# Filler matmuls on the tensor engine around the waits of the second layer (layer-norm, transposes of x1, attention row)

A Trainium2 kernel in raw Bass, reviewed for correctness before it was run.

## The reference

~~~python
import numpy as np
import jax
import jax.numpy as jnp
def _softmax(x, axis=-1):
    return jax.nn.softmax(x, axis=axis)
def _gelu(x):
    return jax.nn.gelu(x, approximate=True)
def _silu(x):
    return jax.nn.silu(x)
def _sigmoid(x):
    return jax.nn.sigmoid(x)
def _layernorm(x, axis=-1, eps=1e-05):
    m = jnp.mean(x, axis=axis, keepdims=True)
    v = jnp.var(x, axis=axis, keepdims=True)
    return (x - m) / jnp.sqrt(v + eps)
def _scatter_add(tgt, idx, src, axis=0):
    return tgt.at[idx].add(src)
def _segment_sum(src, seg, n):
    return jax.ops.segment_sum(src, seg, n)
kernel_name = 'mk_gnn_resnorm_d2_gnn_r64_3adfcb'
def setup_inputs(seed: int=0):
    np.random.seed(seed)
    _w = jnp.asarray
    def _rec_inputs():
        import jax
        import jax.numpy as jnp
        _gk = jax.random.key(seed)
        x = -0.0003929 + 0.9999 * jax.random.normal(jax.random.fold_in(_gk, 1), (256, 1024), jnp.float32)
        src = jax.random.randint(jax.random.fold_in(_gk, 2), (8192,), 0, 256, jnp.int32)
        dst = jax.random.randint(jax.random.fold_in(_gk, 3), (8192,), 0, 256, jnp.int32)
        _o = jnp.argsort(dst, stable=True)
        src = src[_o]
        dst = dst[_o]
        return (x, src, dst)
    x, src, dst = _rec_inputs()
    def _L0_gnn_setup():
        import jax, jax.numpy as jnp
        import numpy as np
        NH, NO = (64, 192)
        N = NH + NO
        E_HH, E_OO, E_HO = (128, 640, 256)
        E = E_HH + E_OO + E_HO
        D = 1024
        key = jax.random.key(seed)
        ks = jax.random.split(key, 12)
        w = lambda k, s: jax.random.normal(k, s, jnp.float32) * 0.02
        return {'n_f': jax.random.normal(ks[0], (N, D), jnp.float32), 'W_hh': w(ks[1], (2 * D, D)), 'b_hh': jnp.zeros((D,), jnp.float32), 'W_oo': w(ks[2], (2 * D, D)), 'b_oo': jnp.zeros((D,), jnp.float32), 'W_ho': w(ks[3], (2 * D, D)), 'b_ho': jnp.zeros((D,), jnp.float32), 'W_a': w(ks[4], (D, 1)), 'b_a': jnp.zeros((1,), jnp.float32), 'W_hn': w(ks[5], (2 * D, D)), 'b_hn': jnp.zeros((D,), jnp.float32), 'W_on': w(ks[6], (2 * D, D)), 'b_on': jnp.zeros((D,), jnp.float32), 'edge_src': jax.random.randint(ks[7], (E,), 0, N, jnp.int32), 'edge_dst': jax.random.randint(ks[8], (E,), 0, N, jnp.int32)}
    _L0_gnn_all = _L0_gnn_setup()
    _L0_gnn_in = {k: v for k, v in _L0_gnn_all.items() if k in ('W_hh', 'b_hh', 'W_oo', 'b_oo', 'W_ho', 'b_ho', 'W_a', 'b_a', 'W_hn', 'b_hn', 'W_on', 'b_on')}
    del _L0_gnn_all
    def _L1_gnn_setup():
        import jax, jax.numpy as jnp
        import numpy as np
        NEG_SLOPE = 0.1
        EPS = 1e-05
        key = jax.random.key(seed)
        k1, k2, k3, k4, k5 = jax.random.split(key, 5)
        N, E, DIN, DOUT = (10000, 2500, 1024, 1024)
        x = jax.random.normal(k1, (N, DIN), dtype=jnp.float32)
        W = jax.random.normal(k2, (DIN, DOUT), dtype=jnp.float32) * 0.02
        a = jax.random.normal(k3, (1, 2 * DOUT), dtype=jnp.float32) * 0.02
        src = jax.random.randint(k4, (E,), 0, N, dtype=jnp.int64)
        dst = jax.random.randint(k5, (E,), 0, N, dtype=jnp.int64)
        return {'x': x, 'W': W, 'a': a, 'src': src, 'dst': dst}
    _L1_gnn_all = _L1_gnn_setup()
    _L1_gnn_in = {k: v for k, v in _L1_gnn_all.items() if k in ('W', 'a')}
    del _L1_gnn_all
    return {'x': x, 'src': src, 'dst': dst, 'L0_gnn_W_hh': _L0_gnn_in['W_hh'], 'L0_gnn_b_hh': _L0_gnn_in['b_hh'], 'L0_gnn_W_oo': _L0_gnn_in['W_oo'], 'L0_gnn_b_oo': _L0_gnn_in['b_oo'], 'L0_gnn_W_ho': _L0_gnn_in['W_ho'], 'L0_gnn_b_ho': _L0_gnn_in['b_ho'], 'L0_gnn_W_a': _L0_gnn_in['W_a'], 'L0_gnn_b_a': _L0_gnn_in['b_a'], 'L0_gnn_W_hn': _L0_gnn_in['W_hn'], 'L0_gnn_b_hn': _L0_gnn_in['b_hn'], 'L0_gnn_W_on': _L0_gnn_in['W_on'], 'L0_gnn_b_on': _L0_gnn_in['b_on'], 'L1_gnn_W': _L1_gnn_in['W'], 'L1_gnn_a': _L1_gnn_in['a']}
def reference(x, src, dst, L0_gnn_W_hh, L0_gnn_b_hh, L0_gnn_W_oo, L0_gnn_b_oo, L0_gnn_W_ho, L0_gnn_b_ho, L0_gnn_W_a, L0_gnn_b_a, L0_gnn_W_hn, L0_gnn_b_hn, L0_gnn_W_on, L0_gnn_b_on, L1_gnn_W, L1_gnn_a):
    import jax
    import jax.numpy as jnp
    def _L0_gnn_ref(n_f, W_hh, b_hh, W_oo, b_oo, W_ho, b_ho, W_a, b_a, W_hn, b_hn, W_on, b_on, edge_src, edge_dst):
        import jax, jax.numpy as jnp
        import numpy as np
        NH, NO = (64, 192)
        N = NH + NO
        E_HH, E_OO, E_HO = (128, 640, 256)
        E = E_HH + E_OO + E_HO
        D = 1024
        feat = jnp.concatenate([n_f[edge_src], n_f[edge_dst]], axis=1)
        e_hh = jax.nn.relu(feat[:E_HH] @ W_hh + b_hh)
        e_oo = jax.nn.relu(feat[E_HH:E_HH + E_OO] @ W_oo + b_oo)
        e_ho = jax.nn.relu(feat[E_HH + E_OO:] @ W_ho + b_ho)
        e_f = jnp.concatenate([e_hh, e_oo, e_ho], axis=0)
        logit = (e_f @ W_a + b_a)[:, 0]
        m = jax.lax.stop_gradient(jax.ops.segment_max(logit, edge_dst, num_segments=N))
        ex = jnp.exp(logit - m[edge_dst])
        den = jax.ops.segment_sum(ex, edge_dst, num_segments=N)
        alpha = ex / den[edge_dst]
        z_f = jax.ops.segment_sum(alpha[:, None] * n_f[edge_src], edge_dst, num_segments=N)
        nf2 = jnp.concatenate([n_f, z_f], axis=1)
        h_new = jax.nn.relu(nf2[:NH] @ W_hn + b_hn)
        o_new = jax.nn.relu(nf2[NH:] @ W_on + b_on)
        return jnp.concatenate([h_new, o_new], axis=0)
    def _L1_gnn_ref(x, W, a, src, dst):
        import jax, jax.numpy as jnp
        import numpy as np
        NEG_SLOPE = 0.1
        EPS = 1e-05
        N = x.shape[0]
        d = W.shape[1]
        h = x @ W
        a_l, a_r = (a[0, :d], a[0, d:])
        al = h @ a_l
        ar = h @ a_r
        e = jnp.exp(-jax.nn.leaky_relu(al[src] + ar[dst], negative_slope=NEG_SLOPE))
        rowsum = jax.ops.segment_sum(e, src, num_segments=N)
        h_prime = jax.ops.segment_sum(e[:, None] * h[dst], src, num_segments=N)
        h_prime = h_prime / (rowsum[:, None] + EPS)
        return jax.nn.elu(h_prime)
    x = _layernorm(x + _L0_gnn_ref(x, L0_gnn_W_hh, L0_gnn_b_hh, L0_gnn_W_oo, L0_gnn_b_oo, L0_gnn_W_ho, L0_gnn_b_ho, L0_gnn_W_a, L0_gnn_b_a, L0_gnn_W_hn, L0_gnn_b_hn, L0_gnn_W_on, L0_gnn_b_on, src, dst), axis=-1)
    x = _layernorm(x + _L1_gnn_ref(x, L1_gnn_W, L1_gnn_a, src, dst), axis=-1)
    return x
_drawn_inputs = setup_inputs
def setup_inputs(seed=0):
    import zlib
    import numpy as np
    out = dict(_drawn_inputs(seed))
    spreads = {'L0_gnn_b_hh': (0.0, 2.0),
     'L0_gnn_b_oo': (0.0, 2.0),
     'L0_gnn_b_ho': (0.0, 0.8),
     'L0_gnn_b_hn': (0.0, 0.1),
     'L0_gnn_b_on': (0.0, 0.1)}
    factors = {'L0_gnn_W_hh': 8.0, 'L0_gnn_W_oo': 8.0, 'L0_gnn_W_ho': 2.998, 'L0_gnn_W_a': 2.766}
    for name, (base, spread) in spreads.items():
        noise = np.random.default_rng([zlib.crc32(name.encode()), seed]).standard_normal(out[name].shape)
        drawn = base * np.exp(spread * noise) if base else spread * noise
        out[name] = jnp.asarray(drawn.astype(out[name].dtype))
    for name, factor in factors.items():
        out[name] = (out[name] * factor).astype(out[name].dtype)
    return out
~~~

## The kernel before

This version passed the check below.

Parts that the change does not touch are left out, as marked.

~~~python
from contextlib import ExitStack
import concourse.bass as bass
from concourse import mybir
P = 128
N = 256
D = 1024
E = 8192
NH = 64
E_HH, E_OO = 128, 640
E_ST = E_HH + E_OO
E_HO = E - E_ST
JH = E_HO // P
JS = JH // 2
JO = E_OO // P
Q = 64
NC = (N // Q) ** 2
U = 4
NT = -(-(JH + NC - 1) // 2) * 2
LAG = 4
NG = 3
NR = 4
KC = D // P
NS = 4
NB = 4
SLOPE, EPS_L1, EPS_LN = 0.1, 1e-5, 1e-5
BIG = 3.0e38
# ... lines 27 to 31 left out
ALU = mybir.AluOpType
ACT = mybir.ActivationFunctionType
AX = mybir.AxisListType.X
def gnn_two_layers(nc, x, src, dst, W_hh, b_hh, W_oo, b_oo, W_ho, b_ho, W_a, b_a, W_hn, b_hn, W_on, b_on,
                   L1_W, L1_a, out):
    ctx = ExitStack()
    with ctx:
        def sb(name, shape, dt=F32, stack=ctx):
            return stack.enter_context(nc.sbuf_tensor(name, shape, dt))
        def sem(name):
            return ctx.enter_context(nc.semaphore(name))
        x_nat = sb("x_nat", [P, 2, D])
        xT_hi = sb("xT_hi", [P, KC, N], F32R)
        xT_lo = sb("xT_lo", [P, KC, N], F32R)
        W_raw = sb("W_raw", [P, NS, 2, D])
        W_hi = sb("W_hi", [P, NB, D], F32R)
        W_lo = sb("W_lo", [P, NB, D], F32R)
        wa_bc = sb("wa_bc", [P, D])
# ... lines 50 to 132 left out
        PT = sb("PT", [P, 2, N], F32, last)
# ... lines 134 to 146 left out
        tab_dram = [nc.dram_tensor(f"table{k}_scratch", [N, D], F32, kind="Internal").ap() for k in range(2)]
        key_dram = nc.dram_tensor("key_rows_scratch", [2, NT, P], U8, kind="Internal").ap()
        ps = ctx.enter_context(nc.psum_tensor("ps", [P, 4096], F32))
# ... lines 150 to 152 left out
        def row_of(t):
            return rows[:, t - 1, :] if t <= NR else last_rows[:]
        def bank(b):
            return ps[:, b * 512:(b + 1) * 512]
        x_in = [sem(f"x_in{k}") for k in range(2)]
# ... lines 158 to 209 left out
        END = {"ooA": 8, "ooB": 16, "hoA": 30, "hh": 40, "hoB": 48, "hn": 76, "upd": 80, "h1": 88}
        UX = END["hoB"] + 2 * NB
        def by_pool(n):
            if n < END["hoB"]:
                return False
            if n < UX:
                return True
            return n % 4 == 3 and n < END["upd"]
        def split(n):
# ... lines 219 to 227 left out
        PE_STAGES = ["xT0", "xT1", "totals", "x_rowsT", "perm0", "perm1", "keysT", "hoB_0", "hoB_1", "PT", "zT0", "zT1", "q1",
                     "x1T0", "x1T1", "h_0", "h_1", "albc", "hp0", "sums", "hp1", "hp2"]
        ACT_STAGES = ["xT0", "xT1", "hh_x", "ooB_out", "C_hh", "C_oo", "L_oo", "L_hh", "counts", "parts", "soft0", "soft1", "zT0", "both0", "zT1",
                      "both1", "q0_low", "q1_low", "sd0", "x1T0", "sd1", "x1T1", "h1_0", "h1_1",
                      "exp0", "exp1", "h_relu0", "h_exp0", "h_exp1", "h_relu1", "h_exp2", "h_relu2", "sd2", "sd3", "out3"]
        DVE_STAGES = ["xT0", "xT1", "tot", "totals", "columns", "ooA_out", "placed0", "placed1", "keys", "key_u8", "hoA_b",
                      "hoA_lo", "hoB_lo", "maxima", "P", "PT", "parts", "zT0",
                      "zT1", "mean0", "x1_0", "mean1", "x1T0", "x1_1", "x1T1", "dots0", "al", "dots1", "lr0", "lr1", "ET0", "ET1",
                      "row_sums", "mean2", "mean3", "out0", "scale3", "out1"]
        def pe_at(s):
# ... lines 238 to 244 left out
        def _(sp):
# ... lines 246 to 249 left out
            for n, (name, W, k) in enumerate(stream):
                if n >= NS:
# ... lines 252 to 254 left out
                    else:
                        sp.wait_ge(lo_made, lo_count(last_of, False))
                    if lo_count(last_of, True):
                        sp.wait_ge(lo_pool, lo_count(last_of, True))
                sp.dma_start(W_raw[:, n % NS, :, :], W[k * P:(k + 2) * P, :].rearrange("(i p) d -> p i d", p=P)) \
                  .then_inc(w_in[n % NS], 16)
# ... lines 261 to 274 left out
        def _(pool):
# ... lines 276 to 280 left out
            ga = nc.gpsimd
            exact = dict(allow_small_or_imprecise_dtypes=True)
            ga.memset(eps_ln[:], EPS_LN).then_inc(eps_made, 1)
            link(ga.memset(ident[:], 0.0))
# ... lines 285 to 305 left out
            def lows(a, b):
                for n in range(a, b):
                    if by_pool(n):
                        pool.wait_ge(hi_made, hi_count(n))
                        ga.tensor_tensor(W_lo[:, ring(n), :], W_raw[:, n // 2 % NS, n % 2, :],
                                         W_hi[:, ring(n), :].bitcast(F32), ALU.subtract).then_inc(lo_pool, 1)
            def fetch_sources(t):
                pool.indirect_dma_start(row_of(t), None, tab_dram[0], bass.IndirectOffsetOnAxis(st_col[:, 0, t:t + 1], 0)) \
# ... lines 314 to 339 left out
            for q in range(2):
                for i, part in enumerate((xT_hi, xT_lo) if q == 0 else (xT_lo, xT_hi)):
                    ga.tensor_copy(x_both[:, :, q, i, :], part[:, :, q * Q:(q + 1) * Q]).then_inc(both_made, 1)
            for t in range(NT):
# ... lines 344 to 355 left out
        def _(act):
# ... lines 357 to 364 left out
            def high(n):
                act.wait_ge(w_in[n // 2 % NS], 16 * (n // 2 // NS + 1))
                if n >= NB:
                    act.wait_ge(chunk_used, before_in_ring(n) + 1)
                sa.copy(W_hi[:, ring(n), :], W_raw[:, n // 2 % NS, n % 2, :]).then_inc(hi_made, 1)
            def highs(a, b):
                for n in range(a + NB, min(b + NB, len(chunks))):
                    high(n)
            def x_high(k):
                act.wait_ge(pe_step, pe_at(f"xT{k}"))
                sa.copy(flat(xT_hi, 4 * k, 4 * k + 4), G0[:, k * D:(k + 1) * D]).then_inc(act_step, 1)
            def places(k):
                own = slice(k * Q, (k + 1) * Q)
# ... lines 378 to 422 left out
            def take(T, kind, b):
                sa.copy(T[:, kind, :, :].rearrange("p h n -> p (h n)"), bank(b)).then_inc(act_step, 1)
            act.wait_ge(counted, 1)
            take(S_cnt, 0, 2)
# ... lines 427 to 521 left out
            def x1_high(h):
                act.wait_ge(pe_step, pe_at(f"x1T{h}"))
                sa.copy(xT_hi[:, :, h * P:(h + 1) * P], G0[:, h * D:(h + 1) * D].rearrange("p (c n) -> p c n", n=P)) \
                    .then_inc(act_step, 1)
            warm_up(ACT.Sqrt, 0)
# ... lines 527 to 530 left out
            highs(END["hn"], END["hn"] + 2)
            act.wait_ge(dve_step, dve_at("mean0"))
            deviation(0, x1[:, 0, :])
            root(0, 1)
# ... lines 535 to 573 left out
        def _(dve):
# ... lines 575 to 585 left out
            def low(n):
                if not by_pool(n):
                    dve.wait_ge(hi_made, hi_count(n))
                    v.tensor_tensor(W_lo[:, ring(n), :], W_raw[:, n // 2 % NS, n % 2, :],
                                    W_hi[:, ring(n), :].bitcast(F32), ALU.subtract).then_inc(lo_made, 1)
            def lows(a, b):
                for n in range(a, b):
                    low(n)
            def x_low(k):
                own = (4 * k, 4 * k + 4)
                dve.wait_ge(act_step, act_at(f"xT{k}"))
                link(v.tensor_tensor(flat(xT_lo, *own), G0[:, k * D:(k + 1) * D], flat(xT_hi, *own).bitcast(F32),
                                     ALU.subtract))
                stage(f"xT{k}")
# ... lines 600 to 633 left out
            dve.wait_ge(pe_step, pe_at("totals"))
            link(v.tensor_copy(totals[:].rearrange("p a c -> p (a c)"), bank(0)[:, 0:2 * NC]))
            stage("totals")
            low(5)
# ... lines 638 to 747 left out
            dve.wait_ge(pe_step, pe_at("perm1"))
            link(v.tensor_copy(key_col[:].rearrange("p k t -> p (k t)"), bank(2)[:, 0:2 * NT]))
            link(v.tensor_copy(keys[:, :, 0:2], key_col[:].rearrange("p k t -> p t k")))
            stage("keys")
            dve.wait_ge(pe_step, pe_at("keysT"))
            link(v.tensor_copy(key_u8[:].rearrange("t k m -> t (k m)"), bank(3)[0:NT, 0:2 * P]))
            stage("key_u8")
            low(28)
# ... lines 756 to 819 left out
            dve.wait_ge(pe_step, pe_at("PT"))
            link(v.tensor_copy(PT[:].rearrange("p h n -> p (h n)"), bank(0)))
            stage("PT")
            lows(UX, UX + NB)
# ... lines 824 to 851 left out
            def x1_low(h):
                dve.wait_ge(act_step, act_at(f"x1T{h}"))
                own = slice(h * P, (h + 1) * P)
                link(v.tensor_tensor(xT_lo[:, :, own], G0[:, h * D:(h + 1) * D].rearrange("p (c n) -> p c n", n=P),
                                     xT_hi[:, :, own].bitcast(F32), ALU.subtract))
                stage(f"x1T{h}")
            dve.wait_ge(act_step, act_at("q0_low"))
            merge(G0[0:Q, D:2 * D], y2[0:Q, 0, :], slice(0, Q))
            dve.wait_ge(act_step, act_at("q1_low"))
            merge(G1[Q:P, 0:D], y2[Q:P, 0, :], slice(Q, P))
            mean(0, "mean0")
            low(END["upd"])
            inverse(0, "sd0")
# ... lines 865 to 937 left out
        def _(pe):
            mm = nc.tensor.matmul
            said = [0]
            def stage(ins, name):
# ... lines 942 to 944 left out
            def split_chunk(n):
                pe.wait_ge(lo_pool if by_pool(n) else lo_made, lo_count(n, by_pool(n)))
                return W_hi[:, ring(n), :], W_lo[:, ring(n), :]
            def dense(a, b, acc, hi, lo, blocks, first, end):
                for n in range(a, b):
                    W1, W0 = split_chunk(n)
                    for m in range(blocks):
                        for x_part, W_parts in ((hi, (W1, W0)), (lo, (W1,))):
                            for f in range(0, D, 512):
                                for W in W_parts:
                                    ins = mm(acc[:, m * D + f:m * D + f + 512], x_part(n - first, m), W[:, f:f + 512],
                                             start=(n == first and x_part is hi and W is W1),
                                             stop=(n == end - 1 and x_part is lo))
                    ins.then_inc(chunk_used, 1)
            def x_dense(a, b, acc, first=None, end=None):
                dense(a, b, acc, lambda c, m: xT_hi[:, c, m * P:(m + 1) * P],
                      lambda c, m: xT_lo[:, c, m * P:(m + 1) * P], 2, a if first is None else first,
                      b if end is None else end)
            def last_of_hoB():
                for m, columns in ((0, (0, 512)), (1, (0,)), (1, (512,))):
                    for n in range(END["hh"] + NB, END["hoB"]):
                        W1, W0 = split_chunk(n)
                        c = n - END["hh"]
                        for part, Ws in ((xT_hi, (W1, W0)), (xT_lo, (W1,))):
                            for f in columns:
                                for W in Ws:
                                    ins = mm(G1[:, m * D + f:m * D + f + 512], part[:, c, m * P:(m + 1) * P],
                                             W[:, f:f + 512], start=False, stop=(c == KC - 1 and part is xT_lo))
                        if columns == (512,):
                            ins.then_inc(chunk_used, 1)
                    if 0 in columns:
                        stage(ins, f"hoB_{m}")
            def open_bank(b):
                mm(bank(b), zero_b[0:1, 0:P], zero_b[0:1, :], start=True, stop=False, skip_group_check=True)
            def transpose_x(k):
                pe.wait_ge(x_in[k], 16)
                for c in range(4 * k, 4 * k + 4):
                    for h in range(2):
                        ins = nc.tensor.transpose(G0[:, c * N + h * P:c * N + (h + 1) * P],
                                                  x_nat[:, h, c * P:(c + 1) * P], ident[:])
                stage(ins, f"xT{k}")
            def hh_dense(a, b):
                for n in range(a, b):
                    row = chunks[n][1]
                    pe.wait_ge(w_in[n // 2 % NS], 16 * (n // 2 // NS + 1))
                    for f in range(0, D, 512):
                        ins = mm(G0[:, f:f + 512], hh_x[:, row // KC, row % KC, :],
                                 W_raw[:, n // 2 % NS, n % 2, f:f + 512], start=(row == 0), stop=(row == 2 * KC - 1))
                    ins.then_inc(chunk_used, 1)
            def hoA_dense(a, b):
                for n in range(a, b):
                    x_dense(n, n + 1, G1, n - chunks[n][1], n - chunks[n][1] + KC)
            def perm(s):
                pe.wait_ge(dve_step, dve_at(f"placed{s}"))
                for j in range(JS):
                    ins = mm(bank(2)[:, 0:2 * NT], pos_oh[:, :, j], tile_val[:, j, :, :].rearrange("p k t -> p (k t)"),
                             start=(s == 0 and j == 0), stop=(s == 1 and j == JS - 1), skip_group_check=True)
                stage(ins, f"perm{s}")
            def count_static(kind, tiles, b):
                for t in tiles:
                    for h in range(2):
                        ins = mm(bank(b)[:, h * N:(h + 1) * N], st_oh[:, 1, t, h * P:(h + 1) * P], st_oh[:, 0, t, :],
                                 start=(t == tiles[0] and h == 0), stop=(t == tiles[-1]), skip_group_check=True)
                ins.then_inc(counted, 1)
            def scatter_static(t, nth):
                logits = bank(0 if t == 0 else 2)
                pe.wait_ge(st_made, nth + 1)
                for h in range(2):
                    for r in range(3):
                        ins = mm(logits[:, h * N:(h + 1) * N], st_oh[:, 1, t, h * P:(h + 1) * P], st_scr[:, nth % 2, r, :],
                                 start=(t <= 1 and h == 0 and r == 0), stop=(t in (0, JO) and r == 2), skip_group_check=True)
                ins.then_inc(scattered, 1)
            pe.wait_ge(ident_made, 1)
            transpose_x(0)
            transpose_x(1)
            pe.wait_ge(dve_step, dve_at("xT0"))
            x_dense(0, 3, G1, 0, END["ooA"])
            pe.wait_ge(setup_done, 1)
            pe.wait_ge(dve_step, dve_at("tot"))
            mm(bank(0)[:, 0:NC], tri[:], tot[:], start=True, stop=True)
            stage(mm(bank(0)[:, NC:2 * NC], ones_b[:], tot[:], start=True, stop=True), "totals")
            x_dense(3, 6, G1, 0, END["ooA"])
            pe.wait_ge(x_rows_in, 32)
            pe.wait_ge(dve_step, dve_at("totals"))
            for k in range(2):
                for c in range(KC):
                    ins = nc.tensor.transpose(G0[:, (k * KC + c) * P:(k * KC + c + 1) * P],
                                              x_rows[:, k, c * P:(c + 1) * P], ident[:])
            stage(ins, "x_rowsT")
            x_dense(6, END["ooA"], G1, 0, END["ooA"])
            pe.wait_ge(act_step, act_at("hh_x"))
            x_dense(END["ooA"], END["ooB"], G0)
            pe.wait_ge(dve_step, dve_at("ooA_out"))
            hoA_dense(16, 18)
            pe.wait_ge(act_step, act_at("ooB_out"))
            perm(0)
            hh_dense(18, 20)
            hoA_dense(20, 22)
            perm(1)
            hh_dense(22, 24)
            pe.wait_ge(dve_step, dve_at("keys"))
            for k in range(2):
                ins = nc.tensor.transpose(bank(3)[0:NT, k * P:(k + 1) * P], key_col[:, k, :], ident[:])
            stage(ins, "keysT")
            pe.wait_ge(st_oh_made, 2)
            count_static(0, [0], 2)
            hoA_dense(24, 26)
            pe.wait_ge(dve_step, dve_at("key_u8"))
            count_static(1, range(1, 1 + JO), 3)
            hh_dense(26, 28)
            hoA_dense(28, 30)
            hh_dense(30, END["hh"])
            pe.wait_ge(dve_step, dve_at("hoA_lo"))
            hoB = (G1, END["hh"], END["hoB"])
            x_dense(END["hh"], END["hh"] + 1, *hoB)
            pe.wait_ge(act_step, act_at("C_hh"))
            scatter_static(1, 0)
            scatter_static(2, 1)
            x_dense(END["hh"] + 1, END["hh"] + 2, *hoB)
            scatter_static(3, 2)
            scatter_static(4, 3)
            x_dense(END["hh"] + 2, END["hh"] + 3, *hoB)
            scatter_static(5, 4)
            scatter_static(0, JO)
            x_dense(END["hh"] + 3, END["hh"] + NB, *hoB)
            last_of_hoB()
            pe.wait_ge(act_step, act_at("L_hh"))
            open_bank(0)
            open_bank(1)
            def load(t):
                return nc.values_load_multi_w_load_instructions(
                    steer[0:1, t, :], engines=(mybir.EngineType.PE,), min_val=0, max_val=3 * D,
                    skip_runtime_bounds_check_because="columns by their making")[1]
            def gather(t, sq, dq):
                pe.wait_ge(oh_made, t // 2 + 1)
                if t >= NG:
                    pe.wait_ge(reduced, t - NG + 1)
                acc = ps[:, (1 + t % NG) * D:(2 + t % NG) * D]
                for k, (tab, q) in enumerate(((A_tab, sq), (B_tab, dq))):
                    for n in range(2):
                        ins = mm(acc[:, n * 512:(n + 1) * 512], oh[:, t // 2 % 2, k, t % 2 * P:(t % 2 + 1) * P],
                                 tab[:].rearrange("p q d -> p (q d)")[:, n * 512:][:, bass.ds(q, 512)],
                                 start=(k == 0), stop=(k == 1))
                ins.then_inc(gathered, 1)
            def scatter(t, column):
                pe.wait_ge(scaled, t + 1)
                ins = mm(G0[:, bass.ds(column.with_bounds(min_val=0, max_val=15 * Q), Q)],
                         sc_l[:, t % U, :, :].rearrange("p r n -> p (r n)"), sc_r[:, t % U, :],
                         start=False, stop=False, skip_group_check=True)
                ins.then_inc(scattered, 1)
            for t in range(NT):
                of_source, of_target, column, _ = load(t)
                if t == 0:
                    pe.wait_ge(dve_step, dve_at("hoB_lo"))
                gather(t, of_source, of_target)
                if t >= LAG:
                    scatter(t - LAG, column)
            def update(a, b, parts=(0, 1)):
                for n in range(a, b):
                    name, k = chunks[n]
                    (hi, lo, both), c = ((xT_hi, xT_lo, x_both), (zT_hi, zT_lo, z_both))[k // KC], k % KC
                    W1, W0 = split_chunk(n)
                    first, final = k == 0, k == 2 * KC - 1
                    if n == END["hoB"] + 2:
                        pe.wait_ge(reduced, NT)
                    q = 0 if name == "hn" else 1
                    acc = ps[:, (2 + 2 * q) * 512:(4 + 2 * q) * 512]
                    if 0 in parts:
                        for f in range(0, D, 512):
                            for W in (W1, W0):
                                ins = mm(acc[:, f:f + 512], both[:, c, q, :, :].rearrange("p k n -> p (k n)"),
                                         W[:, f:f + 512], start=first and W is W1, stop=final and W is W0)
                        if parts == (0,) and n == END["upd"] - 1:
                            stage(ins, "q1")
                    if q == 1 and 1 in parts:
                        for part, Ws in ((hi, (W1, W0)), (lo, (W1,))):
                            for f in range(0, D, 512):
                                for W in Ws:
                                    ins = mm(G1[:, D + f:D + f + 512], part[:, c, P:N], W[:, f:f + 512],
                                             start=first and part is hi and W is W1, stop=final and part is lo)
                    if 1 in parts:
                        ins.then_inc(chunk_used, 1)
            pe.wait_ge(both_made, 4)
            pe.wait_ge(reduced, NT - (NT - 1) % NG)
            update(END["hoB"], END["hoB"] + 2)
            for t in range(NT - LAG, NT):
                scatter(t, load(t + LAG)[2])
            update(END["hoB"] + 2, UX)
            pe.wait_ge(dve_step, dve_at("P"))
            for hs in range(2):
                for hd in range(2):
                    ins = nc.tensor.transpose(bank(0)[:, hs * N + hd * P:hs * N + (hd + 1) * P],
                                              S_log[:, 0, hd, hs * P:(hs + 1) * P], ident[:])
            stage(ins, "PT")
            pe.wait_ge(dve_step, dve_at("PT"))
            for s in range(2):
                if s == 1:
                    pe.wait_ge(dve_step, dve_at("zT0"))
                for c in range(4):
                    for hs in range(2):
                        d = 4 * s + c
                        ins = mm(G0[:, c * N:(c + 1) * N], x_nat[:, hs, d * P:(d + 1) * P], PT[:, hs, :],
                                 start=(hs == 0), stop=(hs == 1))
                stage(ins, f"zT{s}")
                update(UX + 2 * s, UX + 2 * s + 2)
                if s == 1:
                    pe.wait_ge(dve_step, dve_at("parts"))
                    for acc, k, columns in ((G0[:, D:2 * D], 0, slice(Q, Q + P)), (G1[:, 0:D], 1, slice(Q, Q + P)),
                                            (G1[:, D:2 * D], 1, slice(0, P))):
                        for f in range(0, D, 512):
                            mm(acc[:, f:f + 512], pick[:, columns], bn_parts[:, k, f:f + 512], start=False, stop=False,
                               skip_group_check=True)
            update(UX + 4, 70)
            pe.wait_ge(dve_step, dve_at("zT1"))
            update(70, END["hn"])
            update(END["hn"], END["upd"], (0,))
            update(END["hn"], END["upd"], (1,))
            def transpose_x1(h):
                pe.wait_ge(dve_step, dve_at(f"x1_{h}"))
                for c in range(KC):
                    ins = nc.tensor.transpose(G0[:, h * D + c * P:h * D + (c + 1) * P], x1[:, h, c * P:(c + 1) * P],
                                              ident[:])
                stage(ins, f"x1T{h}")
            def h_chunk(n, m, columns):
                W1, W0 = split_chunk(n)
                c = n - END["upd"]
                for part, Ws in ((xT_hi, (W1, W0)), (xT_lo, (W1,))):
                    for f in columns:
                        for W in Ws:
                            ins = mm(G1[:, m * D + f:m * D + f + 512], part[:, c, m * P:(m + 1) * P], W[:, f:f + 512],
                                     start=(c == 0 and part is xT_hi and W is W1), stop=(c == KC - 1 and part is xT_lo))
                return ins
            transpose_x1(0)
            pe.wait_ge(dve_step, dve_at("x1T0"))
            for n in range(END["upd"], END["upd"] + NB):
                h_chunk(n, 0, (0, 512))
                if n == END["upd"] + 1:
                    transpose_x1(1)
            pe.wait_ge(dve_step, dve_at("x1T1"))
            for n in range(END["upd"], END["upd"] + NB):
                h_chunk(n, 1, (0, 512)).then_inc(chunk_used, 1)
            for n in range(END["upd"] + NB, END["h1"]):
                ins = h_chunk(n, 0, (0, 512))
            stage(ins, "h_0")
            for n in range(END["upd"] + NB, END["h1"]):
                ins = h_chunk(n, 1, (0,))
            stage(ins, "h_1")
            for n in range(END["upd"] + NB, END["h1"]):
                h_chunk(n, 1, (512,)).then_inc(chunk_used, 1)
            pe.wait_ge(dve_step, dve_at("al"))
            stage(mm(G0[:, 0:N], ones_f[:], y2[:, 0, 0:N], start=True, stop=True), "albc")
            def hp(hs, n, hd):
                return mm(G1[:, hs * D + n * 512:hs * D + (n + 1) * 512], PT[:, hd, hs * P:(hs + 1) * P],
                          h1[:, hd, n * 512:(n + 1) * 512], start=(hd == 0), stop=(hd == 1))
            for hd in range(2):
                pe.wait_ge(dve_step, dve_at(f"ET{hd}"))
                pe.wait_ge(act_step, act_at("h1_1"))
                for n in range(2):
                    ins = hp(0, n, hd)
            stage(ins, "hp0")
            for hs in range(2):
                for hd in range(2):
                    ins = mm(G0[:, 512 + hs * N:512 + hs * N + 1], PT[:, hd, hs * P:(hs + 1) * P], ones_f[:, 0:1],
                             start=(hd == 0), stop=(hd == 1))
            stage(ins, "sums")
            for n in range(2):
                for hd in range(2):
                    ins = hp(1, n, hd)
                stage(ins, f"hp{1 + n}")
_INS = ['x', 'src', 'dst', 'L0_gnn_W_hh', 'L0_gnn_b_hh', 'L0_gnn_W_oo', 'L0_gnn_b_oo', 'L0_gnn_W_ho', 'L0_gnn_b_ho',
        'L0_gnn_W_a', 'L0_gnn_b_a', 'L0_gnn_W_hn', 'L0_gnn_b_hn', 'L0_gnn_W_on', 'L0_gnn_b_on', 'L1_gnn_W', 'L1_gnn_a']
def kernel(**inputs):
    import numpy as _np
    import concourse.bacc as _bacc
    from concourse import mybir as _mybir
    from concourse.bass_utils import run_bass_kernel_spmd as _run
    nc = _bacc.Bacc("TRN2", target_bir_lowering=False, num_devices=1)
    arrays, args = {}, []
    for name in _INS:
        a = _np.ascontiguousarray(inputs[name])
        arrays[f"in_{name}_dram"] = a
        args.append(nc.dram_tensor(f"in_{name}_dram", a.shape, _mybir.dt.from_np(a.dtype), kind="ExternalInput").ap())
    args.append(nc.dram_tensor("out_0_dram", (N, D), F32, kind="ExternalOutput").ap())
    gnn_two_layers(nc, *args)
    r = _run(nc, [arrays], core_ids=[0])
    return r.results[0]["out_0_dram"]
~~~

## The change

The change keeps the PE array active through the waits between the end of layer 0 and the attention of layer 1, so that its clock does not drop back before the dense `h` matmuls and the `hp` matmuls. A helper `keep_busy(times)` issues matmuls on operands already in SBUF and writes the unused result to `bank(3)`, which is idle in these spans. Five or twelve of them go before and after `transpose_x1(0)`, and before and after the `albc` matmul. The first group waits for `mean0`, by which time the layer-0 results held in that bank have been taken out.

~~~diff
--- before.py
+++ after.py
@@ -1164,8 +1164,11 @@
                 for c in range(KC):
                     ins = nc.tensor.transpose(G0[:, h * D + c * P:h * D + (c + 1) * P], x1[:, h, c * P:(c + 1) * P],
                                               ident[:])
                 stage(ins, f"x1T{h}")
+            def keep_busy(times):
+                for _ in range(times):
+                    mm(bank(3), xT_hi[:, 0, P:N], W_hi[:, 0, 0:512], start=True, stop=True, skip_group_check=True)
             def h_chunk(n, m, columns):
                 W1, W0 = split_chunk(n)
                 c = n - END["upd"]
                 for part, Ws in ((xT_hi, (W1, W0)), (xT_lo, (W1,))):
@@ -1173,9 +1176,12 @@
                         for W in Ws:
                             ins = mm(G1[:, m * D + f:m * D + f + 512], part[:, c, m * P:(m + 1) * P], W[:, f:f + 512],
                                      start=(c == 0 and part is xT_hi and W is W1), stop=(c == KC - 1 and part is xT_lo))
                 return ins
+            pe.wait_ge(dve_step, dve_at("mean0"))
+            keep_busy(5)
             transpose_x1(0)
+            keep_busy(12)
             pe.wait_ge(dve_step, dve_at("x1T0"))
             for n in range(END["upd"], END["upd"] + NB):
                 h_chunk(n, 0, (0, 512))
                 if n == END["upd"] + 1:
@@ -1190,10 +1196,12 @@
                 ins = h_chunk(n, 1, (0,))
             stage(ins, "h_1")
             for n in range(END["upd"] + NB, END["h1"]):
                 h_chunk(n, 1, (512,)).then_inc(chunk_used, 1)
+            keep_busy(5)
             pe.wait_ge(dve_step, dve_at("al"))
             stage(mm(G0[:, 0:N], ones_f[:], y2[:, 0, 0:N], start=True, stop=True), "albc")
+            keep_busy(12)
             def hp(hs, n, hd):
                 return mm(G1[:, hs * D + n * 512:hs * D + (n + 1) * 512], PT[:, hd, hs * P:(hs + 1) * P],
                           h1[:, hd, n * 512:(n + 1) * 512], start=(hd == 0), stop=(hd == 1))
             for hd in range(2):
~~~

## The check

The check is the build for the chip, then a run in the instruction-level simulator with its race detector on. The run must end, and the outputs must be finite and agree with the reference within bounds. The ways it can end:

A. it passes
B. a data race: two accesses to the same memory (SBUF, PSUM or DRAM) that nothing orders, a PSUM bank conflict among them
C. a semaphore race: a wait that different increments can meet, or an increment or clear that is not ordered with a wait and can change what the wait sees
D. deadlock or hang: instructions wait on each other for ever, whether the build finds the cycle, the simulator stops, or the run times out
E. NaN or inf turns up in an output or on the way
F. wrong values: finite, but they differ from the reference by more than the check allows
G. a read of memory that was never written or still holds another tile's data, or an access out of bounds
H. the build refuses the kernel: no space, an operand or instruction that the hardware rules do not allow, or a check of the builder such as low-precision accumulation
I. the chip stops the program with an error

## The review, before the run

The Trainium skill's TensorE page says the PE clock halves after an idle window of about 3.4 µs, so the aim is sound. The filler result is never read. What matters is `bank(3)`, the two SBUF operands and the order of the four calls.

**PSUM bank 3.** `bank(3)` is `ps[:, 1536:2048]`, the upper half of `G0[:, D:2 * D]`.
- Before the first call it holds half of the q = 0 result. ACT reads it for `q0_low`. DVE reads it in `merge(G0[0:Q, D:2*D], ...)`, after waiting on `q0_low`. Both come before `mean0`, and PE waits `dve_at("mean0")`. Safe.
- The second call precedes `transpose_x1(1)`, which overwrites the bank in PE order. Safe.
- The third and fourth calls follow PE's wait on DVE's `x1T1`, which itself waits on ACT's `x1T1`. Both readers of `G0[:, D:2*D]` are done. `albc` is in bank 0 and `sums` in bank 1. A later use of bank 3 as scratch in omitted lines is unlikely.
- `start=True` clears written bits in bank 3 only, and no accumulation group is open there.

**`xT_hi[:, 0, P:N]`.** Its next writer is `x1_high(1)`, which waits for `pe_at("x1T1")`. That stage follows the first two filler groups in PE order. The last two groups run after `x1T1` has been seen. Safe.

**`W_hi[:, 0, 0:512]`.** This is a slot of the live weight ring, and it is addressed without `split_chunk`, the helper that waits for the low part and so for the high part.
- Chunks 80..83 must occupy all four slots. The loop over `range(END["upd"], END["upd"] + NB)` uses them for m = 0, and a second loop uses them for m = 1 before incrementing `chunk_used`. One of them is therefore slot 0, whatever `ring` does; with period 4 it is chunk 80.
- The writer is ACT's `high(n)`. `highs(END["hn"], END["hn"] + 2)` expands to `range(80, 82)`, so it writes chunks 80 and 81. It stands just before ACT's own wait on `mean0`, and after `q1_low`, which DVE needs to reach `mean0`.
- Is that write ordered before the first `keep_busy(5)`? PE's new wait is on `mean0`. DVE reaches it through `q0_low`, `q1_low`, the merges and `mean(0, "mean0")`. Its `low(END["upd"])`, which waits on `hi_made` for chunk 80, comes on the line after `mean0`. So PE at `mean0` knows nothing of `high(80)`.
- Is the write ordered after the filler? `high(80)` waits for `chunk_used` to reach `before_in_ring(80) + 1`, which is 77 with period 4. `update(END["hn"], END["upd"], (1,))` supplies that count before the filler is issued. `keep_busy` increments nothing.
- Neither direction is ordered. In time ACT may well finish first, but no semaphore says so. If slot 0 belonged to chunk 82 or 83, the write would come after ACT's `mean0` wait and be equally unordered.

**The later groups on this slot.** `keep_busy(12)` after `transpose_x1(0)` follows `x1_0`, which DVE reaches after `low(80)`, so it is ordered after `high(80)`. The next writer, `high(84)`, waits for chunk 80's `chunk_used`, issued after this group. After chunk 87 the ring has no further writer, and PE has waited for chunk 84 through `split_chunk`.

**Semaphores and hangs.** No increments are added. `mean0` needs nothing from PE beyond what was issued before the wait, so no cycle appears. The dve_step thresholds rise from `mean0` to `x1_0` to `x1T0`.

**Shapes and numerics.** The operands are 128×128 and 128×512 in F32R and the output is one fp32 bank, matching existing calls. Discarded sums cannot alter the output, and both operands have been written long before.

The least trusted place is the first `keep_busy(5)`, which reads `W_hi[:, 0, 0:512]` behind a wait on `mean0` alone.

Chances: A 0.10, B 0.84, C 0.01, D 0.01, E 0.01, F 0.01, G 0.01, H 0.01, I 0.00.

Forecast: B

## The result

The version failed with a data race.

~~~text
RaceCondition: Single-core race (core 0)
READ(W_hi) without proper synchronization with prior op WRITE(W_hi) which is Activation instruction #275, but this READ is only synchronized with Activation instructions through #274.
Prior Instruction I-1155 : ACT TensorCopy wait:S[chunk_used]>=77 out=[dt.float32r@W_hi_set:[[4096, 128], [1, 1024]]] in=[dt.float32@W_raw_set:[[8192, 128], [1, 1024]]]  update:S[hi_made]++1
Current Instruction I-5967 :  PE Matmult wait:S[dve_step]>=20 out=[dt.float32@ps_set+1536:[[4096, 128], [1, 512]]] in=[dt.float32r@W_hi_set:[[4096, 128], [1, 512]], dt.float32r@xT_hi_set+128:[[2048, 128], [1, 128]]] start_tensor_calc=True stop_tensor_calc=True tile_size=(128, 128) tile_position=(0, 0) 
~~~

## The repair

A later version passed the same check. Against the failing version:

~~~diff
--- before.py
+++ after.py
@@ -1161,19 +1161,19 @@
             update(END["hn"], END["upd"], (1,))
             def transpose_x1(h):
                 pe.wait_ge(dve_step, dve_at(f"x1_{h}"))
                 for c in range(KC):
                     ins = nc.tensor.transpose(G0[:, h * D + c * P:h * D + (c + 1) * P], x1[:, h, c * P:(c + 1) * P],
                                               ident[:])
                 stage(ins, f"x1T{h}")
             def keep_busy(times):
                 for _ in range(times):
-                    mm(bank(3), xT_hi[:, 0, P:N], W_hi[:, 0, 0:512], start=True, stop=True, skip_group_check=True)
+                    mm(bank(3), zT_hi[:, 0, 0:P], flat(zT_hi, 0, 2), start=True, stop=True, skip_group_check=True)
             def h_chunk(n, m, columns):
                 W1, W0 = split_chunk(n)
                 c = n - END["upd"]
                 for part, Ws in ((xT_hi, (W1, W0)), (xT_lo, (W1,))):
                     for f in columns:
                         for W in Ws:
                             ins = mm(G1[:, m * D + f:m * D + f + 512], part[:, c, m * P:(m + 1) * P], W[:, f:f + 512],
                                      start=(c == 0 and part is xT_hi and W is W1), stop=(c == KC - 1 and part is xT_lo))
                 return ins
~~~

## Why

The first filler matmul reads a weight-ring slot that ACT has refilled, and nothing orders the two.

**The read.** The tool's `Current Instruction` is a PE matmul with `wait:S[dve_step]>=20`. Counting `DVE_STAGES` from `xT0` as 1, `mean0` is the 20th. The output at `ps_set+1536` is `bank(3)`, since 3 × 512 = 1536. The operand at `xT_hi_set+128` is `xT_hi[:, 0, P:N]`. The other operand, `W_hi_set` with no offset and 512 columns, is `W_hi[:, 0, 0:512]`. This is therefore a filler matmul carrying the new wait `pe.wait_ge(dve_step, dve_at("mean0"))`, in the first `keep_busy(5)`.

**The write.** The `Prior Instruction` is an ACT copy of 1024 columns from `W_raw` to slot 0 of `W_hi`. It carries `wait:S[chunk_used]>=77` and increments `hi_made`, as the copy in `high(n)` does. The threshold is `before_in_ring(n) + 1`, so the earlier user of the slot is chunk 76. With a ring of `NB` = 4 slots, the new one is chunk 80. `highs(END["hn"], END["hn"] + 2)` expands to `range(80, 82)`, which contains that call.

**Why nothing orders them.** ACT may write once PE has incremented `chunk_used` for chunk 76, inside `update(END["hn"], END["upd"], (1,))`. The filler comes later in PE order and increments nothing, so it cannot hold the write back.

In the other direction the new wait tells PE only that DVE has reached `mean0`. DVE waited on ACT's `q1_low` before that. DVE's `low(END["upd"])`, which waits on `hi_made` for chunk 80, stands one line after `mean(0, "mean0")`. So `mean0` carries ACT's progress only to a point before the copy. The tool gives that as through #274, while the write is #275.

The second group is different. It follows `transpose_x1(0)`, which waits on `x1_0`, a DVE stage after `low(80)`. The later groups follow matmuls that took chunk 80 and its successors through `split_chunk`. The fault therefore lies with the first group. The run stopped there, so the rest is by reading.

**The repair.** One line changes. The filler now reads `zT_hi[:, 0, 0:P]` and `flat(zT_hi, 0, 2)`. `zT_hi` is not part of the weight ring. PE has waited on `zT0` and `zT1`, and its `update` calls have read columns `P:N` of `zT_hi` as the `hi` operand before the filler begins. No refill of it is shown afterwards. By its other uses, `flat` over two chunks gives 2 × 256 = 512 columns, so the matmul keeps its size.

This removes the unordered access rather than silencing the checker, because the filler no longer touches memory that another engine is refilling. The wait on `mean0`, the use of `bank(3)` and the counts 5, 12, 5 and 12 are unchanged. With the new operands they passed in the repaired run.

**Not settled.** The report shows a missing order; it does not show that the two accesses overlapped in time. Keeping the old operands and making the first group wait for chunk 80 through `split_chunk` should also order the read (not run), but it would shorten the span that the filler covers. The declaration of `zT_hi` and all its writers are in lines left out; the passing run is the evidence for them.

## On a chip

The chip would give the same missing order, but the output should not change: the filler could read a mixture of chunk 76 and chunk 80, and its sum goes to `bank(3)`, which `transpose_x1(1)` overwrites before it is read. This rests on the code; nothing shown ran the failing version on a chip.

## The review in hindsight

The review was right, in both the letter and the place. The deciding step was to treat `W_hi[:, 0, 0:512]` as a live ring slot, expand `highs(END["hn"], END["hn"] + 2)` to `range(80, 82)`, and ask what a wait on `mean0` proves about ACT. It noted that `low(END["upd"])` stands on the line after `mean0`, so "PE at `mean0` knows nothing of `high(80)`". It also derived the threshold 77 that appears in the tool's message.

Checking the opposite direction mattered as well. Because the matmul that supplies the count of 77 is issued before the filler, the `chunk_used` wait could not order the copy after the filler either.

One small weakness is "A later use of bank 3 as scratch in omitted lines is unlikely". That was a guess about lines left out, not a check. The repaired version keeps `bank(3)` and passed, so the guess did no harm.

## What to carry to other kernels

Work whose result is thrown away still reads its operands, and the race detector holds those reads to the same rule as any other. When adding filler or warm-up matmuls, look first for operands whose last write PE has already waited for and that have no refill ahead. For a slot of a ring, check that PE has waited for its fill and also that the slot is released only after the filler; the helper that waits for the slot gives the first of these, not the second. When a read of a ring slot hangs on another engine's stage, find the refill of that slot and check both directions: whether the stage is signalled after the refill is known to be done, and whether the refill waits for the new reader.
